# A change to a kernel

A Trainium2 kernel in raw Bass. Each change is traced through the code before it is run; then its result is given, and at the end why.

## The inputs

The reference program's inputs, by name, type and shape:

~~~text
r_bottom_output: float32 [512, 128]
ids: int32 [512, 26]
tbl_0: float32 [125000, 128]
tbl_1: float32 [12500, 128]
tbl_2: float32 [1250, 128]
tbl_3: float32 [1000, 128]
tbl_4: float32 [1000, 128]
tbl_5: float32 [1000, 128]
tbl_6: float32 [12500, 128]
tbl_7: float32 [1000, 128]
tbl_8: float32 [1000, 128]
tbl_9: float32 [1250, 128]
tbl_10: float32 [1000, 128]
tbl_11: float32 [12500, 128]
tbl_12: float32 [1250, 128]
tbl_13: float32 [1250, 128]
tbl_14: float32 [12500, 128]
tbl_15: float32 [12500, 128]
tbl_16: float32 [1250, 128]
tbl_17: float32 [1250, 128]
tbl_18: float32 [12500, 128]
tbl_19: float32 [12500, 128]
tbl_20: float32 [1000, 128]
tbl_21: float32 [1250, 128]
tbl_22: float32 [12500, 128]
tbl_23: float32 [1250, 128]
tbl_24: float32 [1000, 128]
tbl_25: float32 [1000, 128]
W_top1: float32 [479, 512]
b_top1: float32 [512]
W_top2: float32 [512, 256]
b_top2: float32 [256]
W_top3: float32 [256, 1]
~~~

## The kernel

This version passes the check below. Lines that stand in the diff are not repeated here, as marked.

~~~python
import concourse.bass as bass
from concourse import mybir
from contextlib import ExitStack
B = 512
D = 128
TABLES = 26
FEATURES = TABLES + 1
TILES = B // 128
LAST = TILES - 1
GROUPS = 32
BANK_GROUPS = GROUPS // 2
ROWS = COLS = FEATURES - 1
KTILES = 4
FIRST = FEATURES - 4 * KTILES
MOVES = [
    (range(7, 11), 0, 10, 0, 14),
    (range(3, 7), 0, 6, 0, 24),
    (range(1, 3), 0, 2, 0, 30)]
WAIT_MOVES = 8
BIAS_QUADRANT, BIAS_ROW = 3, 31
N1, N2 = 512, 256
K2 = N1 // 128
LOOKED_UP = [3, 4, 5, 7, 8, 10, 20, 24, 25]
LOOKED = len(LOOKED_UP)
VOCAB = 1000
VP = 125
# ... lines 27 to 45 stand in the diff
    with ctx:
        def sb(name, shape, dt=fp32):
            return ctx.enter_context(nc.sbuf_tensor(name, shape, dt))
        def pb(name, shape):
            return ctx.enter_context(nc.psum_tensor(name, shape, fp32))
# ... lines 51 to 65 stand in the diff
        bot_hi = sb("bot_hi", [128, TILES, 128], fp32r)
        bot_lo = sb("bot_lo", [128, TILES, 128], fp32r)
        prod = sb("prod", [128, KTILES, 128])
# ... lines 69 to 76 stand in the diff
        b2_lo = sb("b2_lo", [1, N2], fp32r)
        ones = sb("ones", [128, 128])
        ones_r = sb("ones_r", [1, 128], fp32r)
        ident = sb("ident", [128, 128])
        h1 = sb("h1", [128, N1])
        h1T_hi = sb("h1T_hi", [128, K2, 128], fp32r)
        h1T_lo = sb("h1T_lo", [128, K2, 128], fp32r)
        h2w = sb("h2w", [128, N2])
        y = sb("y", [128, TILES])
        pT = [pb(f"pT{i}", [128, 512]) for i in range(2)]
        pG = [pb(f"pG{i}", [128, 2, 512]) for i in range(2)]
        pH1 = pb("pH1", [128, N1])
        pH2 = pb("pH2", [128, N2])
        s_ids = sem("s_ids")
        s_hotids = [sem(f"s_hotids{i}") for i in range(LOOKED)]
        s_tab = [sem(f"s_tab{i}") for i in range(LOOKED)]
        s_tab0_rest = sem("s_tab0_rest")
        s_bot = sem("s_bot")
        s_w = [sem(f"s_w{c}") for c in range(CHUNKS)]
        s_small = sem("s_small")
        s_b2 = sem("s_b2")
# ... lines 98 to 113 stand in the diff
        s_bankv = sem("s_bankv")
        s_banka = sem("s_banka")
        s_bothi = sem("s_bothi")
        s_botlo = sem("s_botlo")
        s_whi = sem("s_whi")
        s_wlo = sem("s_wlo")
        s_gram = sem("s_gram")
        s_gv = sem("s_gv")
        s_ga = sem("s_ga")
        s_stv = sem("s_stv")
        s_sta = sem("s_sta")
        s_moved = sem("s_moved")
        s_movedp = sem("s_movedp")
        s_phi = sem("s_phi")
        s_plo = sem("s_plo")
        s_l1 = sem("s_l1")
        s_h1 = sem("s_h1")
        s_h1p = sem("s_h1p")
        s_h1hi = sem("s_h1hi")
        s_h1lo = sem("s_h1lo")
        s_l2 = sem("s_l2")
# ... lines 135 to 142 stand in the diff
        def bank(t, i):
# ... lines 144 to 158 stand in the diff
            return pG[t % 2][:, half, 0:256].rearrange("p (k b) -> p k b", b=128)
        def first_columns(copy, t, halves, quadrants):
            for s in quadrants:
                last = copy(stage[:, :, 64 * halves[0] + s:64 * (halves[-1] + 1):4].rearrange(
                                "p k (b i) -> p b i k", i=BANK_GROUPS),
                            gram_blocks(t)[32 * s:32 * s + FIRST - 1, halves[0]:halves[-1] + 1, :, 0:FIRST - 1])
            return last
        def last_columns(copy, t, halves, quadrants):
            for s in quadrants:
                for j in range(4):
                    first = FIRST + 4 * j
                    rows = first + 3
                    last = copy(prod[32 * j:32 * j + rows, :, 64 * halves[0] + s:64 * (halves[-1] + 1):4].rearrange(
                                    "p k (b i) -> p b i k", i=BANK_GROUPS),
                                gram_blocks(t)[32 * s:32 * s + rows, halves[0]:halves[-1] + 1, :, first - 1:first + 3])
            return last
        def h1_parts(t):
            if t < LAST:
                return [(pH1[:, :], slice(0, N1))]
            return [(pH1[:, 0:N1 // 2], slice(0, N1 // 2)), (pT[1][:, 0:N1 // 2], slice(N1 // 2, N1))]
        def move(engine, moved, columns, f0, f1, j, row):
            engine.dma_start(prod[32 * j + row:32 * j + row + f1 - f0, 0:len(columns), :],
                             stage[f0:f1, columns[0] - 1:columns[-1], :]).then_inc(moved, 16)
# ... lines 182 to 216 stand in the diff
            for t in range(TILES):
                sp.wait_ge(s_stv, parts_through(t))
                sp.wait_ge(s_sta, parts_through(t))
                if t > 0:
                    sp.wait_ge(s_phi, t)
                    sp.wait_ge(s_plo, t)
                for step in MOVES if t < LAST else MOVES[1:]:
                    move(sp, s_moved, *step)
            sp.wait_ge(s_y, TILES)
            sp.dma_start(out.rearrange("(p t) o -> p (t o)", t=TILES), y[:, :]).then_inc(s_out, 16)
# ... lines 227 to 233 stand in the diff
                                    base=0, pattern=[[-1, 128]], channel_multiplier=1).then_inc(s_ident, 1)
            pool.wait_ge(s_ids, 16)
            for t in range(TILES):
                for i, slots in enumerate(BANKS):
                    if t >= 2:
                        pool.wait_ge(s_bank, 1 + (t - 2) * len(BANKS) + i + 1)
                    for g in slots:
                        f = SLOT_TABLE[g]
                        c = t * TABLES + f
                        nc.gpsimd.indirect_dma_start(
                            out=emb[:, t % 2, g - LOOKED - 1, :], out_offset=None, in_=tables[f],
                            in_offset=bass.IndirectOffsetOnAxis(ap=idx[:, c:c + 1], axis=0),
                        ).then_inc(s_row[t][i], 16)
            pool.wait_ge(s_stv, parts_through(LAST))
            pool.wait_ge(s_sta, parts_through(LAST))
            pool.wait_ge(s_phi, LAST)
            pool.wait_ge(s_plo, LAST)
            move(nc.gpsimd, s_movedp, *MOVES[0])
# ... lines 252 to 258 stand in the diff
                return nc.vector.tensor_tensor(lo, whole, hi, ALU.subtract)
            def low_products(t):
                if t > 0:
                    dve.wait_ge(s_l1, t)
                dve.wait_ge(s_gv, parts_through(t))
                dve.wait_ge(s_phi, t + 1)
                subtract(prod_lo[:, :, :], prod[:, :, :], prod_hi[:, :, :]).then_inc(s_plo, 1)
            def copy_stage(t, halves=(0, 1)):
                dve.wait_ge(s_gram, 2 * t + halves[-1] + 1)
                if t > 0:
                    dve.wait_ge(s_moved, 16 * len(MOVES) * t)
                first_columns(nc.vector.tensor_copy, t, halves, (0, 1)).then_inc(s_stv, 1)
            def copy_products(t, halves=(0, 1)):
                if t == 0:
                    dve.wait_ge(s_prod1, 1)
                else:
                    dve.wait_ge(s_phi, t)
                    dve.wait_ge(s_plo, t)
                last_columns(nc.vector.tensor_copy, t, halves, (0, 1)).then_inc(s_gv, 1)
# ... lines 278 to 284 stand in the diff
                    if t > 0:
                        dve.wait_ge(s_l2, t)
                    subtract(h1T_lo[:, 2 * half:2 * half + 2, :], h1_turned(t, half),
                             h1T_hi[:, 2 * half:2 * half + 2, :]).then_inc(s_h1lo, 1)
            def layer3(t):
                dve.wait_ge(s_l2, t + 1)
                if t > 0:
# ... lines 292 to 321 stand in the diff
            nc.vector.tensor_copy(ones_r[:, :], ones[0:1, :]).then_inc(s_b2, 1)
            nc.vector.tensor_copy(b2_hi[:, :], b2s[:, :]).then_inc(s_b2, 1)
            dve.wait_ge(s_b2, 2)
            subtract(b2_lo[:, :], b2s[:, :], b2_hi[:, :]).then_inc(s_b2, 1)
            copy_bank(1, 0)
            copy_bank(1, 1)
            low_weights(2, 3)
            copy_bank(1, 2)
            copy_bank(1, 3)
            low_weights(3, 4)
            copy_bank(1, 4)
            low_weights(4, KTILES + 1)
            copy_stage(0)
            copy_bank(2, 0)
            copy_bank(2, 1)
            copy_products(0)
            low_products(0)
            copy_stage(1)
            low_weights(KTILES + 1, CHUNKS)
            copy_products(1)
            copy_bank(2, 2)
            low_h1(0)
            copy_bank(2, 3)
            copy_bank(2, 4)
            low_products(1)
            layer3(0)
            copy_stage(2, [0])
            copy_products(2, [0])
            copy_stage(2, [1])
            copy_products(2, [1])
            copy_bank(3, 0)
            copy_bank(3, 1)
            low_h1(1)
            low_products(2)
            copy_bank(3, 2)
            layer3(1)
            copy_bank(3, 3)
            copy_bank(3, 4)
            low_h1(2)
            copy_stage(3, [0])
            copy_products(3, [0])
            copy_stage(3, [1])
            copy_products(3, [1])
            layer3(2)
            low_products(3)
            low_h1(3)
            layer3(3)
# ... lines 369 to 402 stand in the diff
                act.wait_ge(s_gv, parts_through(t))
                act.wait_ge(s_ga, parts_through(t))
                act.wait_ge(s_moved, 16 * (len(MOVES) * (t + 1) - (t == LAST)))
                if t == LAST:
                    act.wait_ge(s_movedp, 16)
                nc.scalar.copy(prod_hi[:, :, :], prod[:, :, :]).then_inc(s_phi, 1)
            def copy_stage(t, halves=(0, 1)):
                act.wait_ge(s_gram, 2 * t + halves[-1] + 1)
                if t > 0:
                    act.wait_ge(s_moved, 16 * len(MOVES) * t)
                first_columns(nc.scalar.copy, t, halves, (2, 3)).then_inc(s_sta, 1)
            def copy_products(t, halves=(0, 1)):
                if t == 0:
                    act.wait_ge(s_prod1, 1)
                else:
                    act.wait_ge(s_phi, t)
                    act.wait_ge(s_plo, t)
                last_columns(nc.scalar.copy, t, halves, (2, 3)).then_inc(s_ga, 1)
            def relu(t, halves=(0, 1)):
                for half in halves:
                    act.wait_ge(s_l1, t + 1 if t < LAST else t + 1 + half)
                    if t > 0:
                        act.wait_ge(s_h1p, 2 * (t - 1) + half + 1)
                    cols = slice(N1 // 2 * half, N1 // 2 * (half + 1))
                    psum = pH1[:, cols] if t < LAST else h1_parts(t)[half][0]
                    nc.scalar.activation(h1[:, cols], psum, ACT.Relu).then_inc(s_h1, 1)
            def high_h1(t, halves=(0, 1)):
                for half in halves:
                    act.wait_ge(s_h1p, 2 * t + half + 1)
                    if t > 0:
                        act.wait_ge(s_l2, t)
                    nc.scalar.copy(h1T_hi[:, 2 * half:2 * half + 2, :], h1_turned(t, half)).then_inc(s_h1hi, 1)
# ... lines 435 to 454 stand in the diff
            copy_bank(1, 1)
            high_weights(2, 3)
            copy_bank(1, 2)
            copy_bank(1, 3)
            high_weights(3, 4)
            copy_bank(1, 4)
            high_weights(4, KTILES + 1)
            copy_stage(0)
            copy_bank(2, 0)
            copy_bank(2, 1)
            copy_products(0)
            high_products(0)
            copy_stage(1)
            high_weights(KTILES + 1, CHUNKS)
            copy_products(1)
            relu(0)
            copy_bank(2, 2)
            high_h1(0)
            copy_bank(2, 3)
            high_products(1)
            copy_bank(2, 4)
            copy_stage(2, [0])
            copy_products(2, [0])
            copy_stage(2, [1])
            copy_products(2, [1])
            relu(1)
            copy_bank(3, 0)
            copy_bank(3, 1)
            high_h1(1)
            high_products(2)
            copy_bank(3, 2)
            copy_bank(3, 3)
            relu(2)
            copy_bank(3, 4)
            high_h1(2)
            copy_stage(3, [0])
            copy_products(3, [0])
            copy_stage(3, [1])
            copy_products(3, [1])
            high_products(3)
            for half in range(2):
                relu(3, [half])
                high_h1(3, [half])
        @block.tensor
        def _(pe):
# ... lines 500 to 518 stand in the diff
                        last = nc.tensor.matmul(gram_blocks(t)[32 * s:32 * s + ROWS, half, i, :],
# ... lines 520 to 535 stand in the diff
                    pe.wait_ge(s_bothi, 1)
                    pe.wait_ge(s_botlo, 1)
# ... lines 538 to 553 stand in the diff
                    layer1_high(t, part)
                    layer1_low(t, part)
            def transpose_h1(t, halves=(0, 1)):
                for half in halves:
                    pe.wait_ge(s_h1, 2 * t + half + 1)
                    for n in range(2):
                        col = 128 * (2 * half + n)
                        last = nc.tensor.transpose(h1_turned(t, half)[:, n, :], h1[:, col:col + 128], ident[:, :])
                    last.then_inc(s_h1p, 1)
            def layer2_high(t, half):
                if half == 0:
                    if t == 0:
                        pe.wait_ge(s_wlo, CHUNKS)
                        pe.wait_ge(s_b2, 3)
                    else:
                        pe.wait_ge(s_y, t)
# ... lines 570 to 580 stand in the diff
            def layer2(t):
                for half in range(2):
                    layer2_high(t, half)
                for half in range(2):
# ... lines 585 to 614 stand in the diff
            gram(0, 0)
            transpose_bank(1, 2)
            transpose_bank(1, 3)
            transpose_bank(1, 4)
            gram(0, 1)
            transpose_bank(2, 0)
            transpose_bank(2, 1)
            gram(1, 0)
            layer1_bottom(0)
            gram(1, 1)
            layer1_products(0)
            transpose_bank(2, 2)
            transpose_h1(0)
            transpose_bank(2, 3)
            layer2(0)
            transpose_bank(2, 4)
            gram(2, 0)
            layer1_bottom(1)
            gram(2, 1)
            layer1_products(1)
            transpose_bank(3, 0)
            transpose_bank(3, 1)
            transpose_h1(1)
            layer2(1)
            transpose_bank(3, 2)
            layer1_bottom(2)
            layer1_products(2)
            transpose_bank(3, 3)
            transpose_bank(3, 4)
            transpose_h1(2)
            gram(3, 0)
            gram(3, 1)
            layer2(2)
            layer1_bottom(3)
            stay_busy(WAIT_MOVES)
            first, second = h1_parts(3)
            layer1_high(3, first)
            layer1_low(3, first)
            layer1_high(3, second)
            transpose_h1(3, [0])
            layer1_low(3, second)
            layer2_high(3, 0)
            transpose_h1(3, [1])
            layer2_low(3, 0)
            layer2_high(3, 1)
            layer2_low(3, 1)
def weight_rows():
    import numpy as np
    zero = FEATURES * (FEATURES - 1) // 2 + D + 1
    feature = [0] + [f + 1 for f in SLOT_TABLE[1:]]
    rows = np.full((4, 32, KTILES + 1), zero)
    place = {(f, g): ((g - FIRST) // 4, f, (g - FIRST) % 4) for g in range(FIRST, FEATURES) for f in range(g)}
    for columns, f0, f1, j, row in MOVES:
        place.update({(f, g): (j, row + f - f0, k) for k, g in enumerate(columns) for f in range(f0, min(f1, g))})
    for (f, g), at in place.items():
        a, b = sorted((feature[f], feature[g]))
        rows[at] = a * (2 * FEATURES - a - 1) // 2 + b - a - 1
    rows[BIAS_QUADRANT, BIAS_ROW, 0] = zero - 1
    rows = rows.reshape(128, KTILES + 1)
    rows[:, KTILES] = zero - 1 - D + np.arange(D)
    return rows
def kernel(**inputs):
    import numpy as np
    import concourse.bacc as bacc
    from concourse import mybir
    from concourse.bass_utils import run_bass_kernel_spmd as run
    nc = bacc.Bacc("TRN2", target_bir_lowering=False, num_devices=1)
    w1 = np.asarray(inputs["W_top1"])
    b1 = np.asarray(inputs["b_top1"])
    ids = np.asarray(inputs["ids"])
    arrays = {"bottom": inputs["r_bottom_output"], "ids": ids}
    arrays["hot_ids"] = ids.reshape(128, TILES, TABLES).transpose(2, 1, 0)[LOOKED_UP].reshape(LOOKED, B)
    arrays.update({f"tbl_{f}": inputs[f"tbl_{f}"] for f in range(TABLES)})
    arrays["w1"] = np.concatenate([w1, b1[None], np.zeros_like(b1[None])])[weight_rows()]
    arrays.update({"w2": inputs["W_top2"], "b2": inputs["b_top2"], "w3": inputs["W_top3"]})
    arrays = {name: np.ascontiguousarray(a) for name, a in arrays.items()}
    aps = {name: nc.dram_tensor(name, a.shape, mybir.dt.from_np(a.dtype), kind="ExternalInput").ap()
           for name, a in arrays.items()}
    out = nc.dram_tensor("out", (B, 1), mybir.dt.float32, kind="ExternalOutput").ap()
    tower(nc, aps["bottom"], aps["ids"], aps["hot_ids"], [aps[f"tbl_{f}"] for f in range(TABLES)],
          aps["w1"], aps["w2"], aps["b2"], aps["w3"], out)
    r = run(nc, [arrays], core_ids=[0])
    return r.results[0]["out"]
~~~

## The check

Each version is built for the chip and then run in the instruction-level simulator with its race detector on. The run must end, and the outputs must be finite and agree with the reference within bounds. A version can fail by a data race, a semaphore race, a deadlock, NaN or inf, wrong values, a read of memory that it has not written, or a refusal by the build. The simulator fills memory that was never written with NaN and refuses most reads of bytes that still belong to an earlier tile.

## Change 1, to the kernel above

~~~diff
--- before.py
+++ after.py
@@ -27,19 +27,22 @@
 VP_MAIN = VP // 16 * 16
 VK = VOCAB // VP
 FIRST_CHUNKS = 2
-RING = 3
-HOT_RING = 14
+SLOTS = 4
 CHUNKS = KTILES + 1 + 2
-CHUNK_RING = 2 * RING
+PAIRS = [range(0, 1)] + [range(i, i + 2) for i in range(1, LOOKED, 2)]
 SLOT_TABLE = [None] + LOOKED_UP + [f for f in range(TABLES) if f not in LOOKED_UP]
 def parts_through(t):
     return t + 1 + sum(halved <= t for halved in (LAST - 1, LAST))
-def dve_tiles(i):
-    return VK - 1 - i % 2
-def act_tiles_before(i):
-    return i * VK - sum(dve_tiles(j) for j in range(i))
+def table_slot(i):
+    return 0 if i == 0 else (i + 1) % SLOTS
+def pair_slots(pair):
+    return slice(table_slot(pair[0]), table_slot(pair[0]) + len(pair))
+def pair_of(i):
+    return (i + 1) // 2
+def slot_before(i):
+    return {3: 0}.get(i, i - SLOTS)
 BANKS = [range(g, min(g + 4, FEATURES)) for g in range(LOOKED + 1, FEATURES, 4)]
-def tower(nc, bottom, ids, hot_ids, tables, w1, w2, b2, w3, out):
+def tower(nc, bottom, ids, hot_ids, tables, w1_in, w2_in, b2, w3, out):
     fp32, fp32r, i32 = mybir.dt.float32, mybir.dt.float32r, mybir.dt.int32
     ALU, ACT = mybir.AluOpType, mybir.ActivationFunctionType
     ctx = ExitStack()
@@ -51,15 +54,13 @@
         def sem(name):
             return ctx.enter_context(nc.semaphore(name))
         idx = sb("idx", [128, TILES * TABLES], i32)
-        hot = sb("hot", [128, RING, B], i32)
-        row0 = sb("row0", [VP, 1], i32)
-        row0f = sb("row0f", [VP, 1])
-        minus_k = sb("minus_k", [VP, 2])
-        tab = sb("tab", [128, RING, VK, D])
-        tab_hi = sb("tab_hi", [VP, 2, VK, D], fp32r)
-        tab_lo = sb("tab_lo", [VP, 2, VK, D], fp32r)
-        square = sb("square", [VP, B])
-        onehot = sb("onehot", [VP, HOT_RING, B], fp32r)
+        hot = sb("hot", [128, SLOTS, B], i32)
+        row = sb("row", [VP, VK], i32)
+        rowf = sb("rowf", [VP, VK])
+        tab = sb("tab", [128, SLOTS, VK, D])
+        high = sb("high", [128, SLOTS, VK, D], fp32r)
+        low = sb("low", [128, SLOTS, VK, D], fp32r)
+        onehot = sb("onehot", [VP, VK, 2, B], fp32r)
         bot = sb("bot", [128, TILES, D])
         emb = sb("emb", [128, 2, TABLES - LOOKED, D])
         embT = sb("embT", [128, TILES, 128, FEATURES])
@@ -69,8 +70,6 @@
         stage = sb("stage", [FIRST - 1, FIRST - 1, 128])
         prod_hi = sb("prod_hi", [128, KTILES, 128], fp32r)
         prod_lo = sb("prod_lo", [128, KTILES, 128], fp32r)
-        w_hi = sb("w_hi", [128, CHUNKS, N1], fp32r)
-        w_lo = sb("w_lo", [128, CHUNKS, N1], fp32r)
         b2s = sb("b2s", [1, N2])
         w3s = sb("w3s", [128, N2])
         b2_hi = sb("b2_hi", [1, N2], fp32r)
@@ -98,16 +97,13 @@
         s_ident0 = sem("s_ident0")
         s_ident = sem("s_ident")
         s_row0 = sem("s_row0")
-        s_row0f = sem("s_row0f")
-        s_rel = sem("s_rel")
+        s_rowf = sem("s_rowf")
         s_ones = sem("s_ones")
         s_prod1 = sem("s_prod1")
         s_row = [[sem(f"s_row{t}_{k}") for k in range(len(BANKS))] for t in range(TILES)]
         s_tabhi = sem("s_tabhi")
         s_tablo = sem("s_tablo")
-        s_hotv = sem("s_hotv")
-        s_sq = sem("s_sq")
-        s_hota = sem("s_hota")
+        s_hot = sem("s_hot")
         s_look = sem("s_look")
         s_lookc = sem("s_lookc")
         s_bank = sem("s_bank")
@@ -135,8 +131,14 @@
         s_y = sem("s_y")
         s_out = sem("s_out")
         block = ctx.enter_context(nc.Block())
-        w1_hi, w1_lo = w_hi[:, 0:KTILES + 1, :], w_lo[:, 0:KTILES + 1, :]
-        w2_hi, w2_lo = (w[:, KTILES + 1:, :].rearrange("p c (k n) -> p (c k) n", n=N2) for w in (w_hi, w_lo))
+        w_hi, w_lo = (w.rearrange("p s k d -> p (s k d)").rearrange("p (c n) -> p c n", n=N1) for w in (high, low))
+        def chunk_place(c):
+            return (c + SLOTS) % (2 * SLOTS)
+        def w1(split, k):
+            return split[:, chunk_place(k), :]
+        def w2(split, k):
+            half = slice(N2 * (k % 2), N2 * (k % 2 + 1))
+            return split[:, chunk_place(KTILES + 1 + k // 2), half]
         def bank_slots(t, i):
             slots = BANKS[i]
             return embT[:, t, :, slots[0]:slots[-1] + 1].rearrange("d p f -> d f p")
@@ -144,15 +146,19 @@
             return pT[(t * len(BANKS) + i) % 2][:, 0:128 * len(BANKS[i])].rearrange(
                 "d (f p) -> d f p", p=128)
         def hot_rows(i, k):
-            return onehot[:, (i * VK + k) % HOT_RING, :]
-        def wait_hot_free(engine, i, k):
-            if i * VK + k >= HOT_RING:
-                engine.wait_ge(s_look, i * VK + k - HOT_RING + 1)
+            pair = PAIRS[pair_of(i)]
+            return onehot[:, k, i - pair[0], :]
+        def found(n):
+            return pG[n % 2][:, 0:len(PAIRS[n]), :]
         def chunk(c):
-            table = (LOOKED + (c % CHUNK_RING) // 2) % RING
-            return tab[:, table, VK // 2 * (c % 2):VK // 2 * (c % 2 + 1), :].rearrange("p k d -> p (k d)")
-        def even(t, i):
-            return (t * len(BANKS) + i) % 2 == 0
+            place = chunk_place(c)
+            return tab[:, place // 2, VK // 2 * (place % 2):VK // 2 * (place % 2 + 1), :].rearrange("p k d -> p (k d)")
+        def on_dve(t, i):
+            return t > 0 and (t * len(BANKS) + i) % 2 == 0
+        def copied_through(t, i):
+            places = [(u, j) for u in range(TILES) for j in range(len(BANKS))]
+            through = places[:t * len(BANKS) + i + 1]
+            return sum(on_dve(*p) for p in through), sum(not on_dve(*p) for p in through)
         def gram_blocks(t):
             return pG[t % 2][:, :, 0:BANK_GROUPS * COLS].rearrange("p b (i c) -> p b i c", c=COLS)
         def h1_turned(t, half):
@@ -182,35 +188,37 @@
         @block.sync
         def _(sp):
             def load_table(i, p0, p1, k0, k1, loaded):
-                sp.dma_start(tab[p0:p1, i % RING, k0:k1, :], tables[LOOKED_UP[i]].rearrange(
+                sp.dma_start(tab[p0:p1, table_slot(i), k0:k1, :], tables[LOOKED_UP[i]].rearrange(
                     "(p k) d -> p k d", k=VK)[p0:p1, k0:k1, :]).then_inc(loaded, 16)
             def load_lookup(i):
-                if i >= RING:
-                    sp.wait_ge(s_look, (i - RING + 1) * VK)
-                sp.dma_start(hot[:, i % RING, :], hot_ids[i:i + 1, :].broadcast_to([128, B])).then_inc(s_hotids[i], 16)
+                before = slot_before(i)
+                if before >= 0:
+                    sp.wait_ge(s_hot, (pair_of(before) + 1) * VK)
+                sp.dma_start(hot[:, table_slot(i), :],
+                             hot_ids[i:i + 1, :].broadcast_to([128, B])).then_inc(s_hotids[i], 16)
+                if before >= 0:
+                    sp.wait_ge(s_tablo, before + 1)
                 load_table(i, 0, VP_MAIN, 0, VK, s_tab[i])
                 load_table(i, VP_MAIN, VP, 0, VK, s_tab[i])
             def load_weights(c):
-                if c < CHUNK_RING:
-                    sp.wait_ge(s_look, (LOOKED - RING + c // 2 + 1) * VK)
-                else:
-                    sp.wait_ge(s_wlo, c - CHUNK_RING + 1)
+                tables_before = [i for i in range(LOOKED) if table_slot(i) == chunk_place(c) // 2]
+                sp.wait_ge(s_tablo, tables_before[-1] + 1)
                 if c <= KTILES:
-                    dst, src = chunk(c), w1[:, c, :]
+                    dst, src = chunk(c), w1_in[:, c, :]
                 else:
                     dst = chunk(c).rearrange("p (k n) -> p k n", n=N2)
-                    src = w2.rearrange("(k p) n -> p k n", p=128)[:, 2 * (c - KTILES - 1):2 * (c - KTILES), :]
+                    src = w2_in.rearrange("(k p) n -> p k n", p=128)[:, 2 * (c - KTILES - 1):2 * (c - KTILES), :]
                 sp.dma_start(dst, src).then_inc(s_w[c], 16)
             sp.dma_start(idx[:, :], ids.rearrange("(p t) f -> p (t f)", t=TILES)).then_inc(s_ids, 16)
             load_table(0, 0, VP_MAIN, 0, VK // 2, s_tab[0])
             load_table(0, VP_MAIN, VP, 0, VK, s_tab[0])
             load_table(0, 0, VP_MAIN, VK // 2, VK, s_tab0_rest)
-            sp.dma_start(bot[:, :, :], bottom.rearrange("(p t) d -> p t d", t=TILES)).then_inc(s_bot, 16)
             load_lookup(1)
             load_lookup(2)
+            sp.dma_start(bot[:, :, :], bottom.rearrange("(p t) d -> p t d", t=TILES)).then_inc(s_bot, 16)
             sp.dma_start(b2s[:, :], b2.unsqueeze(0)).then_inc(s_small, 16)
             sp.dma_start(w3s[:, :], w3.rearrange("n o -> o n").broadcast_to([128, N2])).then_inc(s_small, 16)
-            for i in range(RING, LOOKED):
+            for i in range(3, LOOKED):
                 load_lookup(i)
             for c in range(CHUNKS):
                 load_weights(c)
@@ -227,7 +235,7 @@
             sp.wait_ge(s_out, 16)
         @block.gpsimd
         def _(pool):
-            nc.gpsimd.iota(row0[:, :], [[0, 1]], base=0, channel_multiplier=VK).then_inc(s_row0, 1)
+            nc.gpsimd.iota(row[:, :], [[1, VK]], base=0, channel_multiplier=VK).then_inc(s_row0, 1)
             nc.gpsimd.memset(ident[:, :], 0.0).then_inc(s_ident0, 1)
             pool.wait_ge(s_ident0, 1)
             nc.gpsimd.affine_select(out=ident[:, :], in_=ident[:, :], compare_op=ALU.not_equal, fill=1.0,
@@ -252,7 +260,7 @@
         @block.vector
         def _(dve):
             def copy_bank(t, i):
-                if even(t, i):
+                if on_dve(t, i):
                     dve.wait_ge(s_bank, 1 + t * len(BANKS) + i + 1)
                     nc.vector.tensor_copy(bank_slots(t, i), bank(t, i)).then_inc(s_bankv, 1)
             def subtract(lo, whole, hi):
@@ -278,7 +286,7 @@
             def low_weights(c0, c1):
                 for c in range(c0, c1):
                     dve.wait_ge(s_whi, c + 1)
-                    subtract(w_lo[:, c, :], chunk(c), w_hi[:, c, :]).then_inc(s_wlo, 1)
+                    subtract(w1(w_lo, c), chunk(c), w1(w_hi, c)).then_inc(s_wlo, 1)
             def low_h1(t):
                 for half in range(2):
                     dve.wait_ge(s_h1hi, 2 * t + half + 1)
@@ -292,30 +300,31 @@
                     dve.wait_ge(s_y, t)
                 nc.vector.scalar_tensor_tensor(out=h2w[:, :], in0=pH2[:, :], scalar=0.0, in1=w3s[:, :],
                                                op0=ALU.max, op1=ALU.mult, accum_out=y[:, t:t + 1]).then_inc(s_y, 1)
-            for m in range(2):
-                nc.vector.memset(minus_k[:, m:m + 1], -float(VK - 2 + m))
+            def low_table(i):
+                dve.wait_ge(s_tabhi, i + 2)
+                subtract(low[0:VP, table_slot(i), :, :], tab[0:VP, table_slot(i), :, :],
+                         high[0:VP, table_slot(i), :, :]).then_inc(s_tablo, 1)
             nc.vector.memset(ones[:, :], 1.0).then_inc(s_ones, 1)
             dve.wait_ge(s_row0, 1)
-            nc.vector.tensor_copy(row0f[:, :], row0[:, :]).then_inc(s_row0f, 1)
-            dve.wait_ge(s_row0f, 1)
-            for i in range(LOOKED):
-                dve.wait_ge(s_hotids[i], 16)
-                nc.vector.tensor_scalar(hot[0:VP, i % RING, :], hot[0:VP, i % RING, :], row0f[:, :], None,
-                                        ALU.subtract).then_inc(s_rel, 1)
-                dve.wait_ge(s_rel, i + 1)
-                for k in range(dve_tiles(i)):
-                    wait_hot_free(dve, i, k)
-                    nc.vector.tensor_scalar(hot_rows(i, k), hot[0:VP, i % RING, :], float(k), None,
-                                            ALU.is_equal).then_inc(s_hotv, 1)
-                dve.wait_ge(s_tabhi, i + 2)
-                if i >= 2:
-                    dve.wait_ge(s_look, (i - 1) * VK)
-                subtract(tab_lo[:, i % 2, :, :], tab[0:VP, i % RING, :, :], tab_hi[:, i % 2, :, :]).then_inc(s_tablo, 1)
-                if 2 <= i < 2 + len(BANKS):
-                    copy_bank(0, i - 2)
+            nc.vector.tensor_copy(rowf[:, :], row[:, :]).then_inc(s_rowf, 1)
+            dve.wait_ge(s_rowf, 1)
+            for n, pair in enumerate(PAIRS):
+                for i in pair:
+                    dve.wait_ge(s_hotids[i], 16)
+                following = PAIRS[n + 1] if n + 1 < len(PAIRS) else []
+                for k in range(VK):
+                    if n > 0:
+                        dve.wait_ge(s_look, (n - 1) * VK + k + 1)
+                    nc.vector.tensor_scalar(onehot[:, k, 0:len(pair), :], hot[0:VP, pair_slots(pair), :],
+                                            rowf[:, k:k + 1], None, ALU.is_equal).then_inc(s_hot, 1)
+                    if n > 0 and k == VK // 2 - 1 and following:
+                        low_table(following[0])
+                if n == 0:
+                    low_table(0)
+                    low_table(following[0])
+                if following:
+                    low_table(following[-1])
             low_weights(0, FIRST_CHUNKS)
-            for i in range(LOOKED - 2, len(BANKS)):
-                copy_bank(0, i)
             dve.wait_ge(s_bothi, 1)
             subtract(bot_lo[:, :, :], embT[:, :, :, 0], bot_hi[:, :, :]).then_inc(s_botlo, 1)
             dve.wait_ge(s_small, 32)
@@ -369,34 +378,32 @@
         @block.scalar
         def _(act):
             def copy_bank(t, i):
-                if not even(t, i):
+                if not on_dve(t, i):
                     act.wait_ge(s_bank, 1 + t * len(BANKS) + i + 1)
                     nc.scalar.copy(bank_slots(t, i), bank(t, i)).then_inc(s_banka, 1)
-            def start_lookup(i):
-                if i >= 2:
-                    act.wait_ge(s_look, (i - 1) * VK)
+            def high_table(i):
+                before = slot_before(i)
+                if before >= 0:
+                    act.wait_ge(s_look, (pair_of(before) + 1) * VK)
                 step = VK // 2 if i == 0 else VK
                 for k in range(0, VK, step):
                     if k == 0:
                         act.wait_ge(s_tab[i], 32)
                     else:
                         act.wait_ge(s_tab0_rest, 16)
-                    nc.scalar.copy(tab_hi[:, i % 2, k:k + step, :], tab[0:VP, i % RING, k:k + step, :]).then_inc(s_tabhi, 1)
-                act.wait_ge(s_rel, i + 1)
-                for k in range(dve_tiles(i), VK):
-                    n = act_tiles_before(i) + k - dve_tiles(i)
-                    if n > 0:
-                        act.wait_ge(s_hota, n)
-                    nc.scalar.activation(square[:, :], hot[0:VP, i % RING, :], ACT.Square,
-                                         bias=minus_k[:, k - VK + 2:k - VK + 3]).then_inc(s_sq, 1)
-                    act.wait_ge(s_sq, n + 1)
-                    wait_hot_free(act, i, k)
-                    nc.scalar.activation(hot_rows(i, k), square[:, :], ACT.Relu,
-                                         bias=ones[0:VP, 0:1], scale=-1.0).then_inc(s_hota, 1)
+                    nc.scalar.copy(high[0:VP, table_slot(i), k:k + step, :],
+                                   tab[0:VP, table_slot(i), k:k + step, :]).then_inc(s_tabhi, 1)
+            def copy_found(n):
+                pair = PAIRS[n]
+                act.wait_ge(s_look, (n + 1) * VK)
+                nc.scalar.copy(embT[:, :, :, 1 + pair[0]:2 + pair[-1]].rearrange("d t p f -> d f (t p)"),
+                               found(n)).then_inc(s_lookc, 1)
             def high_weights(c0, c1):
                 for c in range(c0, c1):
                     act.wait_ge(s_w[c], 16)
-                    nc.scalar.copy(w_hi[:, c, :], chunk(c)).then_inc(s_whi, 1)
+                    tables_before = [i for i in range(LOOKED) if table_slot(i) == chunk_place(c) // 2]
+                    act.wait_ge(s_look, (pair_of(tables_before[-1]) + 1) * VK)
+                    nc.scalar.copy(w1(w_hi, c), chunk(c)).then_inc(s_whi, 1)
             def high_products(t):
                 if t > 0:
                     act.wait_ge(s_l1, t)
@@ -435,20 +442,22 @@
             act.dma_start(hot[:, 0, :], hot_ids[0:1, :].broadcast_to([128, B])).then_inc(s_hotids[0], 16)
             act.wait_ge(s_ones, 1)
             nc.scalar.copy(prod[:, :, :], ones[:, :].unsqueeze(1).broadcast_to([128, KTILES, 128])).then_inc(s_prod1, 1)
-            start_lookup(0)
-            for i in range(LOOKED):
-                if i + 1 < LOOKED:
-                    start_lookup(i + 1)
+            for i in range(3):
+                high_table(i)
+            for n in range(len(PAIRS)):
+                copy_found(n)
+                if n + 2 < len(PAIRS):
+                    for i in PAIRS[n + 2]:
+                        high_table(i)
+                elif n + 2 == len(PAIRS):
+                    high_weights(0, FIRST_CHUNKS)
+                if n == 0:
+                    act.wait_ge(s_bank, 1)
+                    nc.scalar.copy(embT[:, :, :, 0],
+                                   pT[1][:, :].rearrange("d (t p) -> d t p", p=128)).then_inc(s_banka, 1)
                 else:
-                    high_weights(0, FIRST_CHUNKS)
-                if i == 0:
-                    act.wait_ge(s_bank, 1)
-                    nc.scalar.copy(embT[:, :, :, 0], pT[1][:, :].rearrange("d (t p) -> d t p", p=128)).then_inc(s_banka, 1)
-                act.wait_ge(s_look, (i + 1) * VK)
-                nc.scalar.copy(embT[:, :, :, 1 + i], pG[i % 2][:, 0, :].rearrange(
-                    "d (t p) -> d t p", p=128)).then_inc(s_lookc, 1)
-                if 0 < i <= len(BANKS):
-                    copy_bank(0, i - 1)
+                    copy_bank(0, n - 1)
+            copy_bank(0, len(BANKS) - 1)
             act.wait_ge(s_banka, 1)
             nc.scalar.copy(bot_hi[:, :, :], embT[:, :, :, 0]).then_inc(s_bothi, 1)
             copy_bank(1, 0)
@@ -500,19 +509,24 @@
             def transpose_bank(t, i):
                 slots = BANKS[i]
                 pe.wait_ge(s_row[t][i], 16 * len(slots))
-                n = (t * len(BANKS) + i) // 2
-                if not even(t, i):
-                    pe.wait_ge(s_banka, 1 + n)
-                elif n > 0:
-                    pe.wait_ge(s_bankv, n)
+                n = t * len(BANKS) + i - 2
+                if n < 0:
+                    pe.wait_ge(s_banka, 1)
+                else:
+                    by_dve, by_act = copied_through(n // len(BANKS), n % len(BANKS))
+                    if on_dve(n // len(BANKS), n % len(BANKS)):
+                        pe.wait_ge(s_bankv, by_dve)
+                    else:
+                        pe.wait_ge(s_banka, 1 + by_act)
                 for m, g in enumerate(slots):
                     last = nc.tensor.transpose(bank(t, i)[:, m, :], emb[:, t % 2, g - LOOKED - 1, :], ident[:, :])
                 last.then_inc(s_bank, 1)
             def gram(t, half):
                 if half == 0:
-                    copied = (t + 1) * len(BANKS)
-                    pe.wait_ge(s_bankv, (copied + 1) // 2)
-                    pe.wait_ge(s_banka, 1 + copied // 2)
+                    by_dve, by_act = copied_through(t, len(BANKS) - 1)
+                    if by_dve:
+                        pe.wait_ge(s_bankv, by_dve)
+                    pe.wait_ge(s_banka, 1 + by_act)
                 for i in range(BANK_GROUPS):
                     for s in range(4):
                         p = 4 * (half * BANK_GROUPS + i) + s
@@ -520,16 +534,18 @@
                                                 embT[:, t, p, 0:ROWS], embT[:, t, p, 1:FEATURES], start=True, stop=True)
                 last.then_inc(s_gram, 1)
             def high_terms(psum, a_hi, b_hi, b_lo, start, ready):
-                for k in range(b_hi.shape[1]):
+                for k in range(len(b_hi)):
                     ready(k)
-                    nc.tensor.matmul(psum, a_hi[:, k, :], b_hi[:, k, :], start=start and k == 0, stop=False)
-                    nc.tensor.matmul(psum, a_hi[:, k, :], b_lo[:, k, :], start=False, stop=False)
+                    nc.tensor.matmul(psum, a_hi[:, k, :], b_hi[k], start=start and k == 0, stop=False)
+                    nc.tensor.matmul(psum, a_hi[:, k, :], b_lo[k], start=False, stop=False)
             def low_terms(psum, a_lo, b_hi, stop, ready):
-                K = b_hi.shape[1]
-                for k in range(K):
+                for k in range(len(b_hi)):
                     ready(k)
-                    last = nc.tensor.matmul(psum, a_lo[:, k, :], b_hi[:, k, :], start=False, stop=stop and k == K - 1)
+                    last = nc.tensor.matmul(psum, a_lo[:, k, :], b_hi[k], start=False,
+                                            stop=stop and k == len(b_hi) - 1)
                 return last
+            def w1_rows(split, ktiles, cols):
+                return [w1(split, k)[:, cols] for k in ktiles]
             def layer1_bottom(t):
                 if t == 0:
                     pe.wait_ge(s_wlo, KTILES + 1)
@@ -538,16 +554,17 @@
                 else:
                     pe.wait_ge(s_h1, 2 * t)
                 for psum, cols in h1_parts(t):
-                    high_terms(psum, bot_hi[:, t:t + 1, :], w1_hi[:, KTILES:, cols], w1_lo[:, KTILES:, cols], True,
-                               lambda k: None)
-                    low_terms(psum, bot_lo[:, t:t + 1, :], w1_hi[:, KTILES:, cols], False, lambda k: None)
+                    high_terms(psum, bot_hi[:, t:t + 1, :], w1_rows(w_hi, [KTILES], cols),
+                               w1_rows(w_lo, [KTILES], cols), True, lambda k: None)
+                    low_terms(psum, bot_lo[:, t:t + 1, :], w1_rows(w_hi, [KTILES], cols), False, lambda k: None)
             def layer1_high(t, part):
                 psum, cols = part
-                high_terms(psum, prod_hi, w1_hi[:, 0:KTILES, cols], w1_lo[:, 0:KTILES, cols], False,
+                high_terms(psum, prod_hi, w1_rows(w_hi, range(KTILES), cols),
+                           w1_rows(w_lo, range(KTILES), cols), False,
                            lambda k: pe.wait_ge(s_phi, t + 1))
             def layer1_low(t, part):
                 psum, cols = part
-                low_terms(psum, prod_lo, w1_hi[:, 0:KTILES, cols], True,
+                low_terms(psum, prod_lo, w1_rows(w_hi, range(KTILES), cols), True,
                           lambda k: pe.wait_ge(s_plo, t + 1)).then_inc(s_l1, 1)
             def layer1_products(t):
                 for part in h1_parts(t):
@@ -570,11 +587,12 @@
                     nc.tensor.matmul(pH2[:, :], ones_r[:, :], b2_hi[:, :], start=True, stop=False)
                     nc.tensor.matmul(pH2[:, :], ones_r[:, :], b2_lo[:, :], start=False, stop=False)
                 tiles = slice(2 * half, 2 * half + 2)
-                high_terms(pH2[:, :], h1T_hi[:, tiles, :], w2_hi[:, tiles, :], w2_lo[:, tiles, :], False,
+                high_terms(pH2[:, :], h1T_hi[:, tiles, :], [w2(w_hi, k) for k in (2 * half, 2 * half + 1)],
+                           [w2(w_lo, k) for k in (2 * half, 2 * half + 1)], False,
                            lambda k: pe.wait_ge(s_h1hi, 2 * t + half + 1))
             def layer2_low(t, half):
                 tiles = slice(2 * half, 2 * half + 2)
-                last = low_terms(pH2[:, :], h1T_lo[:, tiles, :], w2_hi[:, tiles, :], half == 1,
+                last = low_terms(pH2[:, :], h1T_lo[:, tiles, :], [w2(w_hi, k) for k in (2 * half, 2 * half + 1)], half == 1,
                                  lambda k: pe.wait_ge(s_h1lo, 2 * t + half + 1))
                 if half == 1:
                     last.then_inc(s_l2, 1)
@@ -585,30 +603,37 @@
                     layer2_low(t, half)
             def stay_busy(n):
                 for _ in range(n):
-                    nc.tensor.matmul(pT[0][:, :], w1_hi[:, 0, 0:128], w1_hi[:, 0, :], start=True, stop=True)
-            for i in range(LOOKED):
-                if i >= 2:
-                    pe.wait_ge(s_lookc, i - 1)
+                    nc.tensor.matmul(pT[0][:, :], w1(w_hi, 0)[:, 0:128], w1(w_hi, 0), start=True, stop=True)
+            def look(n, i, k, split, start, stop):
+                return nc.tensor.matmul(found(n)[:, i - PAIRS[n][0], :], split[0:VP, table_slot(i), k, :],
+                                        hot_rows(i, k), start=start, stop=stop)
+            for k in range(VK):
+                pe.wait_ge(s_tabhi, 1 if k < VK // 2 else 2)
+                pe.wait_ge(s_hot, k + 1)
+                look(0, 0, k, high, k == 0, False)
+            pe.wait_ge(s_tablo, 1)
+            for k in range(VK):
+                look(0, 0, k, low, False, k == VK - 1).then_inc(s_look, 1)
+            for n in range(1, len(PAIRS)):
+                pair = PAIRS[n]
+                if n >= 2:
+                    pe.wait_ge(s_lookc, n - 1)
+                pe.wait_ge(s_tablo, pair[-1] + 1)
                 for k in range(VK):
-                    pe.wait_ge(s_tabhi, i + 1 if i == 0 and k < VK // 2 else i + 2)
-                    if k < dve_tiles(i):
-                        pe.wait_ge(s_hotv, i * VK - act_tiles_before(i) + k + 1)
-                    else:
-                        pe.wait_ge(s_hota, act_tiles_before(i) + k - dve_tiles(i) + 1)
-                    nc.tensor.matmul(pG[i % 2][:, 0, :], tab_hi[:, i % 2, k, :], hot_rows(i, k),
-                                     start=(k == 0), stop=False)
-                pe.wait_ge(s_tablo, i + 1)
-                for k in range(VK):
-                    nc.tensor.matmul(pG[i % 2][:, 0, :], tab_lo[:, i % 2, k, :], hot_rows(i, k),
-                                     start=False, stop=(k == VK - 1)).then_inc(s_look, 1)
-                if i == 0:
+                    pe.wait_ge(s_hot, n * VK + k + 1)
+                    for i in pair:
+                        look(n, i, k, high, k == 0, False)
+                    for i in pair:
+                        last = look(n, i, k, low, False, k == VK - 1)
+                    last.then_inc(s_look, 1)
+                if n == 1:
                     pe.wait_ge(s_ident, 1)
                     pe.wait_ge(s_bot, 16)
                     for t in range(TILES):
                         last = nc.tensor.transpose(pT[1][:, 128 * t:128 * (t + 1)], bot[:, t, :], ident[:, :])
                     last.then_inc(s_bank, 1)
-                elif i <= len(BANKS):
-                    transpose_bank(0, i - 1)
+                transpose_bank(0, n - 1)
+            transpose_bank(0, len(BANKS) - 1)
             transpose_bank(1, 0)
             transpose_bank(1, 1)
             pe.wait_ge(s_lookc, LOOKED)
~~~

### Trace

1. The diff in order.
 - Constants: `RING`, `HOT_RING` and `CHUNK_RING` become `SLOTS = 4`. `PAIRS` is new, with `table_slot`, `pair_slots`, `pair_of` and `slot_before`.
 - SBUF: `hot` and `tab` get 4 slots. `row`/`rowf` become [125, 8]. `high`/`low` replace the split tables and `w_hi`/`w_lo`. `onehot` becomes [125, 8, 2, 512].
 - Semaphores: `s_rowf` and `s_hot` replace five others; `s_look` and `s_lookc` stay.
 - Helpers: weight views over `high`/`low`, `found(n)` over `pG[n % 2]`, `chunk`, `on_dve`, `copied_through`.
 - SP: table, id and weight loads take new waits; `bot` is loaded later.
 - Pool: `iota` fills 8 columns.
 - DVE: one compare per (pair, k), then `low_table`.
 - ACT: `high_table`, `copy_found`, new `high_weights` waits, and every tile 0 bank copy.
 - PE: bank waits, weight operands as lists, lookup in pairs. The last context line is `pe.wait_ge(s_lookc, LOOKED)`.

2. Space, in bytes per partition.
 - `idx` 416, `hot` 8192, `row` and `rowf` 64, `tab`/`high`/`low` 49152, `onehot` 32768: 90592.
 - `bot` 2048, `emb` 17408, `embT` 55296, `bot_hi`/`bot_lo` 4096, `prod` 2048, `stage` 5120, `prod_hi`/`prod_lo` 4096: 180704 so far.
 - The remaining buffers add 12816, giving 193520.
 - The Trainium skill (SBUF) gives about 208 KiB usable, 212992 bytes. It fits. The PSUM tensors are unchanged: 2 + 4 + 1 + 1 banks.

3. Pair numbers. `PAIRS = [range(0, 1)] + [range(i, i + 2) for i in range(1, LOOKED, 2)]` with `LOOKED` 9 gives (0), (1,2), (3,4), (5,6), (7,8), so five pairs. `table_slot` gives 0; 2,3; 0,1; 2,3; 0,1. Each pair is adjacent, so `pair_slots` is a valid slice.

4. Is a slot overwritten while still read? Table 3 reuses slot 0.
 - SP waits `s_hot` >= 8 before refilling `hot`, and `s_tablo` >= 1 before refilling `tab`. `low_table(0)` itself waits on `s_tabhi`, so the ACT read of `tab` is over too.
 - `high_table(3)` waits `s_look` >= 8, which is the last low matmul of pair 0. `low_table(3)` waits `s_tabhi` >= 5, so it follows that.
 - Tables 5 and 6 follow tables 1 and 2 with `s_look` >= 16; table 8 follows table 4 with 24. Table 4 enters an unused slot and merely waits on table 0.
 - This closes.

5. Is `onehot` rewritten too early? For pair 1, k = 0, DVE waits `(n - 1) * VK + k + 1` = 1, the low matmul of k = 0, and the high matmul on that plane was earlier on PE. For pair 4, k = 7, it waits 32. PE completes matmuls in program order, as the Trainium skill (TensorE) says. Closed.

6. Are the accumulation groups legal? `found(n)[:, i - PAIRS[n][0], :]` puts the two tables of a pair in the two separate banks of `pG[n % 2]`, each starting at `k == 0`. Reuse from pair 2 waits `s_lookc` >= 1, and pair 4 waits 3. ACT reads only after `s_look` >= `(n + 1) * VK`. Clearing one bank does not touch the other, so this closes.

7. Do the new operands hold? `copy_found` writes `embT[:, :, :, 1 + pair[0]:2 + pair[-1]]` merged over (t p): the t stride is 128 × 27, so the merge is regular. `high` viewed flat is 4 × 8 × 128 = 4096 elements, eight chunks of 512. `chunk_place` gives 4, 5, 6, 7, 0, 1, 2, and `chunk(c)` names the same places in `tab`.
 - `high_weights(0)` overwrites slot 2, last used by table 5, after `s_look` >= 32. Chunk 4 in slot 0 follows table 7 with 40. Low chunks follow through `s_whi`.
 - No fault here.

8. Does the lookup loop itself stall?
 - ACT issues `high_table` 0 to 2, which needs only loads. DVE finishes pair 0 and makes low tables 0, 1 and 2. PE finishes pair 0, so `s_look` is 8.
 - ACT runs `copy_found(0)`, then high tables 3 and 4, before it waits on `s_bank`. DVE pair 1 needs `low_table(3)` after k = 3, which that ACT work permits. PE then finishes pair 1 and transposes `bot`, so `s_bank` is 1.
 - PE's `transpose_bank(0, 0)` waits `s_banka` >= 1, supplied by ACT's copy in n = 0. In n = 1 ACT does `copy_found(1)`, tables 5 and 6, then `copy_bank(0, 0)`.
 - At n = 3, PE's `transpose_bank(0, 2)` has n = 0 and waits `s_banka` >= 2, which `copy_bank(0, 0)` gives. ACT's n = 3 work is `copy_found(3)`, `high_weights(0, 2)` and `copy_bank(0, 2)`.
 - At n = 4 ACT does `copy_found(4)` and `copy_bank(0, 3)`, then `copy_bank(0, 4)`. The loop ends.

9. After the loop PE issues bank (0,4), then (1,0) and (1,1). These wait on copies of (0,2), (0,3) and (0,4), all on ACT because `on_dve` is false for t = 0. All are met. Next comes `pe.wait_ge(s_lookc, LOOKED)`, a wait for 9. What raises `s_lookc`? The removed line raised it once per table, nine times. The only remaining printed increment is `found(n)).then_inc(s_lookc, 1)` inside `copy_found`, called in `for n in range(len(PAIRS))`: five increments of 1. The final value is 5, and 5 < 9.

10. Could an omitted line raise it? The part of the ACT block that holds the lookup copies is printed in full by the hunks, and the copies that feed `s_lookc` appear there alone. The omitted tails belong to other work such as `h1_turned` or layer 2. The in-loop PE waits are already rewritten to `n - 1` and peak at 3, which agrees with counting pairs.

11. Consequence. PE never reaches `gram(0, 0)`, so `s_gram` stays 0. DVE and ACT stop at `copy_stage(0)`, which waits `s_gram` >= 2. SP stops waiting for `s_stv`, and Pool for `s_bank` of later tiles. Nothing among these can raise `s_lookc`, so the block never ends.

12. Weighing. Steps 2 to 8 found no certain refusal, race or early stall. The count of step 9 is certain on every schedule: a wait for nine with five increments. The forecast is a hang on PE at the first Gram stage, before any output is written.

Verdict before the run: it deadlocks (chance of passing: 2 in 100).

### Result

The version deadlocked.

~~~text
DeadlockException: Deadlock detected!
simulate(): machine quiescent with 18 timeline(s) still parked — deadlock:
  core 0 I-110: parked on SemWait { wait: SyncWait { sync_type: semaphore, id: 171, ant_name: Some("s_stv"), wait_mode: sem_ge_imm, wait_value: Some(1), wait_reg: None }, receive_overhead_ns: 0 }
  core 0 I-1121: parked on SemWait { wait: SyncWait { sync_type: semaphore, id: 160, ant_name: Some("s_lookc"), wait_mode: sem_ge_imm, wait_value: Some(9), wait_reg: None }, receive_overhead_ns: 12 }
  core 0 I-332: parked on SemWait { wait: SyncWait { sync_type: semaphore, id: 161, ant_name: Some("s_bank"), wait_mode: sem_ge_imm, wait_value: Some(9), wait_reg: None }, receive_overhead_ns: 8 }
  core 0 I-486: parked on SemWait { wait: SyncWait { sync_type: semaphore, id: 161, ant_name: Some("s_bank"), wait_mode: sem_ge_imm, wait_value: Some(10), wait_reg: None }, receive_overhead_ns: 7 }
[cut]
~~~

## Trying a fix

Step 9 found this: `I-1121` is PE at `s_lookc` >= 9, and `copy_found` gives only 5. After 8 increments of `s_bank`, its waits for 9 and 10 cannot pass, nor `s_stv` >= 1. The message is cut. A repair must count `len(PAIRS)` copies.

~~~diff
--- before.py
+++ after.py
@@ -637,5 +637,5 @@
             transpose_bank(1, 0)
             transpose_bank(1, 1)
-            pe.wait_ge(s_lookc, LOOKED)
+            pe.wait_ge(s_lookc, len(PAIRS))
             gram(0, 0)
             transpose_bank(1, 2)
~~~

The fifth increment follows the copy of tables 7 and 8, so the wait for 5 still covers every looked-up column of `embT` and every read of `pG` before `gram(0, 0)` rewrites it. The other `s_lookc` waits already count pairs, and no buffer grows. The weight stages run past this point for the first time; their slots and waits agree when recounted, but a race in the left-out lines remains possible, a small risk. Chance of passing: 91 in 100.

The patched version passed the check.

The pass confirms that five copies satisfy the wait and that no second fault was hidden from the check; the patched version was not run on a chip. The patch cures the fault and gives up nothing. "A repair must count `len(PAIRS)` copies" is too strong: `copy_found` could also copy each table of the pair alone and raise `s_lookc` once per table, with the in-loop waits recounted. "A race in the left-out lines" is false too: every marked range stands in the diff.

## Why change 1 failed

The rule, from the code: a wait for at least a count completes only if enough increments exist. Before the change the ACT loop copied each table alone, so `s_lookc` reached `LOOKED`. On a chip the increments would be equally missing, though none was run, and the Trainium skill's page on debugging hangs lists unsatisfiable semaphore waits as a cause.

The trace in hindsight. Step 9 decided it.

Step 11 is false in "DVE and ACT stop at `copy_stage(0)`". Both stop earlier, since `s_bank` ends at 8 (one for the bottom, five for tile 0, two for (1,0) and (1,1)): ACT at `copy_bank(1, 2)`, which needs 9, and DVE at `copy_bank(1, 3)`, which needs 10.

Step 10 is false in "The omitted tails belong to other work": every marked range stands in the diff, so nothing there is omitted and the count of five can be confirmed outright.

The pass of the patched version does not prove the orderings of steps 4 to 8 on a chip.

To carry over. When a change merges several operations into one, so that a semaphore is raised once per group, recount every wait on that semaphore, including unchanged ones outside the rewritten loop.
